# A change to a kernel

A Trainium2 kernel in Tile for eight cores. Each change is traced through the code before it is run; then its result is given, and at the end why.

## The kernel

This version passes the check below.

~~~python
from concourse import bass, mybir
F32, BF16, U32 = mybir.dt.float32, mybir.dt.bfloat16, mybir.dt.uint32
A = mybir.AluOpType
ACT = mybir.ActivationFunctionType
AP = bass.AP
def input_shard_spec():
    c = ("core_a", "core_b", "hbm")
    return {"x": (c, None, None), "ctx_1024": (c, None, None)}
NT, NS, H, E8, FI = 100, 361, 256, 8, 1024
P, L = 12, 32
W = NT + 2 * (P - 1)
BIG = 1.0e30
def view(t, p0, n, off, dims):
    b = t[p0 : p0 + n]
    return AP(b.tensor, b.offset + off, [list(b.ap[0])] + [list(d) for d in dims])
def kernel(tc, ins, outs):
    nc = tc.nc
    x_in, ctx_in, out = ins["x"], ins["ctx_1024"], outs[0]
    g1_in, b1_in = ins["L0_ffn_ln1_g"], ins["L0_ffn_ln1_b"]
    g2_in, b2_in = ins["L0_ffn_ln2_g"], ins["L0_ffn_ln2_b"]
    aw_in, gw_in = ins["L0_ffn_attn_w"], ins["L0_ffn_gate_w"]
    wg_in, wu_in, wd_in = ins["L0_ffn_gate_proj"], ins["L0_ffn_up_proj"], ins["L0_ffn_down_proj"]
    V, S, G, PE = nc.vector, nc.scalar, nc.gpsimd, nc.tensor
    from contextlib import ExitStack
    with tc.manual_schedule(), ExitStack() as st, ExitStack() as s1:
        sb = st.enter_context(tc.tile_pool(name="sb", bufs=1))
        psM = st.enter_context(tc.psum_pool(name="psM", bufs=3))
        psD = st.enter_context(tc.psum_pool(name="psD", bufs=1))
        sw = s1.enter_context(tc.tile_pool(name="sw", bufs=1))
        wn = s1.enter_context(tc.tile_pool(name="wn", bufs=3))
        rot = s1.enter_context(tc.tile_pool(name="rot", bufs=3))
        psT = s1.enter_context(tc.psum_pool(name="psT", bufs=2))
        psU = s1.enter_context(tc.psum_pool(name="psU", bufs=1))
        xb = sb.tile([NT, H], BF16, name="xb")
        nc.sync.dma_start(out=xb[:], in_=x_in[0])
        cb = sb.tile([128, 3, H], BF16, name="cb")
        nc.scalar.dma_start(out=cb[:, 0:2, :], in_=ctx_in[0, 0:256, :].rearrange("(m r) d -> r m d", r=128))
        G.memset(cb[96:128, 2, :], 0.0)
        nc.sync.dma_start(out=cb[0 : NS - 256, 2, :], in_=ctx_in[0, 256:NS, :])
        jb = sb.tile([128, 512], BF16, name="jb")
        V.memset(jb[:], 0.0)
        pd = psD.tile([128, 512], F32, name="pd")
        def spin(n, w=512):
            for _ in range(n):
                PE.matmul(pd[:, 0:w], lhsT=jb[:, 0:128], rhs=jb[:, 0:w], start=True, stop=True)
        idb = sb.tile([128, 128], BF16, name="idb")
        fib = sb.tile([128, 128], BF16, name="fib")
        idf = sb.tile([128, 128], F32, name="idf")
        for t_, base, step in ((idb, 0, -1), (fib, -127, 1), (idf, 0, -1)):
            V.memset(t_[:], 0.0)
            G.affine_select(out=t_[:], in_=t_[:], compare_op=A.not_equal, fill=1.0, base=base, pattern=[[step, 128]], channel_multiplier=1)
        eps = sb.tile([128, 2], F32, name="eps")
        V.memset(eps[:, 0:1], 1e-5)
        V.memset(eps[:, 1:2], 1e-10)
        warm = sb.tile([128, 1], F32, name="warm")
        S.activation(out=warm[:], in_=eps[:, 0:1], func=ACT.Sqrt)
        ones = sb.tile([128, 128], F32, name="ones")
        V.memset(ones[:], 1.0)
        c256 = sb.tile([1, 128], F32, name="c256")
        V.memset(c256[:], 256.0)
        Sd = sw.tile([128, 6, W], F32, name="Sd")
        G.memset(Sd[:], BIG)
        R = sw.tile([64, L + 1, W + 1], F32, name="R")
        V.memset(R[:, :, 0:1], BIG)
        for q in (0, 32):
            V.memset(R[q : q + 1, 0, 0:1], 0.0)
        mm = [sb.tile([64, L + 1], F32, name="mm%d" % i) for i in range(2)]
        for t_ in mm:
            V.memset(t_[:, 0:1], 0.0)
        Dd = sw.tile([64, L + 1, W], F32, name="Dd")
        G.memset(Dd[:], BIG)
        gT = sb.tile([128, E8, 2, FI], BF16, name="gT")
        uT = sb.tile([128, E8, 2, FI], BF16, name="uT")
        dT = sb.tile([128, E8, 8, H], BF16, name="dT")
        wts = {}
        def load_weights(i):
            e, n = divmod(i, 3)
            if n < 2:
                wt = wn.tile([128, 8, H], BF16, name="wt")
                nc.sync.dma_start(out=wt[:], in_=(wg_in, wu_in)[n][e].rearrange("(t p) h -> p t h", p=128))
            else:
                wt = wn.tile([128, 2, FI], BF16, name="wd")
                nc.sync.dma_start(out=wt[:], in_=wd_in[e].rearrange("(m p) i -> p m i", p=128))
            wts[i] = wt
        for i in range(2):
            load_weights(i)
        def moments(name, src):
            st6 = sb.tile([NT, 6], F32, name=name + "6")
            mv = sb.tile([NT, 2], F32, name=name + "mv")
            V.bn_stats(out=st6[:], in_=src)
            V.bn_aggr(out=mv[:], in_=st6[:])
            return mv
        def normed(name, src, mv, rs):
            o = sb.tile([NT, H], F32, name=name)
            V.tensor_scalar(out=o[:], in0=src, scalar1=mv[:, 0:1], scalar2=rs, op0=A.subtract, op1=A.mult)
            return o
        NP = 384
        aa = sb.tile([128, 3], F32, name="aa")
        junk = sw.tile([128, 2, H], F32, name="junk")
        cT = sw.tile([128, 2, 2, NP], F32, name="cT")
        xT = sb.tile([128, 2, NT], F32, name="xT")
        bb = sb.tile([1, NT], F32, name="bb")
        arow = sb.tile([1, NS], F32, name="arow")
        mv0 = moments("l0", xb[:])
        r0 = sb.tile([NT, 2], F32, name="r0")
        S.activation(out=r0[:, 0:1], in_=mv0[:, 1:2], func=ACT.Sqrt, bias=eps[0:NT, 0:1])
        V.scalar_tensor_tensor(out=junk[0 : NS - 256, 0, :], in0=cb[0 : NS - 256, 2, :], scalar=1.0, in1=cb[0 : NS - 256, 2, :], op0=A.mult, op1=A.mult, accum_out=aa[0 : NS - 256, 2:3])
        V.reciprocal(out=r0[:, 0:1], in_=r0[:, 0:1])
        xl = normed("xl", xb[:], mv0, r0[:, 0:1])
        V.tensor_scalar(out=r0[:, 1:2], in0=mv0[:, 1:2], scalar1=r0[:, 0:1], scalar2=r0[:, 0:1], op0=A.mult, op1=A.mult)
        S.activation(out=junk[:, 1, :], in_=cb[:, 1, :], func=ACT.Square, accum_out=aa[:, 1:2])
        spin(5)
        pn = psT.tile([128, 8, 128], BF16, name="ps")
        pa = psM.tile([128, 512], F32, name="pm")
        pb = psM.tile([128, 512], F32, name="pm")
        def forward(m):
            for k in range(2):
                PE.transpose(pn[:, 2 * m + k, :], cb[:, m, k * 128 : (k + 1) * 128], idb[:])
        def backward(m, c0, c1, dst, d0):
            n = min(128, NS - 128 * m)
            for k in range(2):
                PE.matmul(dst(k, d0, d0 + c1 - c0), lhsT=cb[0:n, m, k * 128 : (k + 1) * 128], rhs=fib[0:n, 128 - n + c0 : 128 - n + c1], start=True, stop=True)
        def on_a(k, a, b):
            return pa[:, 128 * k + a : 128 * k + b]
        def on_b(k, a, b):
            return pb[:, 256 * k + a : 256 * k + b]
        forward(0)
        backward(2, 0, 105, on_a, 0)
        backward(1, 0, 23, on_a, 105)
        S.copy(out=cT[:, 0, :, 0:128], in_=pn[:, 0:2, :])
        S.copy(out=cT[:, 1, :, 0:128], in_=pa[:, 0:256].rearrange("p (k c) -> p k c", k=2))
        forward(1)
        forward(2)
        backward(1, 23, 128, on_b, 0)
        backward(0, 0, 128, on_b, 105)
        ps = psM.tile([128, 512], F32, name="pm")
        for k in range(2):
            PE.transpose(ps[:, k * NT : (k + 1) * NT], xl[:, k * 128 : (k + 1) * 128], idf[0:NT, 0:NT])
        PE.transpose(ps[0:1, 2 * NT : 3 * NT], r0[:, 1:2], idf[0:NT, 0:NT])
        V.tensor_scalar(out=xT[:].rearrange("p k c -> p (k c)"), in0=ps[:, 0 : 2 * NT], scalar1=-2.0, scalar2=None, op0=A.mult)
        V.tensor_copy(out=bb[:], in_=ps[0:1, 2 * NT : 3 * NT])
        S.activation(out=junk[:, 1, :], in_=cb[:, 0, :], func=ACT.Square, accum_out=aa[:, 0:1])
        ps = psM.tile([128, 512], F32, name="pm")
        for m in (2, 1, 0):
            n = min(128, NS - 128 * m)
            PE.transpose(ps[0:1, 128 * m : 128 * m + n], aa[0:n, m : m + 1], idf[0:n, 0:n])
        S.copy(out=arow[:], in_=view(ps, 0, 1, NS - 1, [[-1, NS]]))
        S.copy(out=cT[:, 0, :, 128:NP], in_=pn[:, 2:6, :].rearrange("p (m k) c -> p k m c", k=2))
        S.copy(out=cT[:, 1, :, 128:NS], in_=pb[:].rearrange("p (k c) -> p k c", k=2)[:, :, 0 : NS - 128])
        for m in range(3):
            n = min(128, NS - 128 * m)
            nq = -(-n // 32)
            sc = aa[0:n, m : m + 1]
            pf = psM.tile([128, 512], F32, name="pm")
            pr = psM.tile([128, 512], F32, name="pm")
            for dr, ps in ((0, pf), (1, pr)):
                for k in range(2):
                    PE.matmul(ps[0:n, 0:NT], lhsT=cT[:, dr, k, 128 * m : 128 * m + n], rhs=xT[:, k, :], start=(k == 0), stop=False)
                PE.matmul(ps[0:n, 0:NT], lhsT=c256[:, 0:n], rhs=bb[:], start=False, stop=(dr == 0))
                if dr == 1:
                    PE.matmul(ps[0:n, 0:NT], lhsT=arow[:, 128 * m : 128 * m + n], rhs=ones[0:1, 0:NT], start=False, stop=True)
            d2 = rot.tile([128, NT], F32, name="d2")
            if m == 2:
                S.activation(out=d2[0:n, :], in_=pf[0:n, 0:NT], func=ACT.Relu, bias=sc)
            else:
                V.tensor_scalar(out=d2[0:n, :], in0=pf[0:n, 0:NT], scalar1=sc, scalar2=0.0, op0=A.add, op1=A.max)
            for q in range(nq):
                p = 4 * m + q
                w = min(32, n - 32 * q)
                S.activation(out=Sd[32 * q : 32 * q + w, m, 2 * p : 2 * p + NT], in_=d2[32 * q : 32 * q + w, :], func=ACT.Sqrt)
            for q in range(nq):
                p = 4 * m + q
                w = min(32, n - 32 * q)
                dst, src = Sd[32 * q : 32 * q + w, 3 + m, 2 * p : 2 * p + NT], view(pr, 32 * q, w, NT - 1, [[-1, NT]])
                if m == 2:
                    S.activation(out=dst, in_=src, func=ACT.Relu)
                else:
                    V.tensor_scalar(out=dst, in0=src, scalar1=0.0, scalar2=None, op0=A.max)
            S.activation(out=Sd[0:n, 3 + m, 8 * m : 8 * m + 106], in_=Sd[0:n, 3 + m, 8 * m : 8 * m + 106], func=ACT.Sqrt)
            for dr in range(2):
                (nc.sync, nc.scalar)[dr].dma_start(out=Dd[32 * dr + 4 * m : 32 * dr + 4 * m + 4, 1 : L + 1, 8 * m : W], in_=Sd[:, 3 * dr + m, 8 * m : W])
        awn = sw.tile([128, 2, H], BF16, name="awn")
        G.dma_start(out=awn[:], in_=aw_in.rearrange("(m r) d -> r m d", r=128))
        gb = sb.tile([128, 4, 2], BF16, name="gb")
        for n, a in enumerate((g1_in, b1_in, g2_in, b2_in)):
            G.dma_start(out=gb[:, n, :], in_=a.rearrange("(k p) -> p k", p=128), allow_slow_non_contiguous=True)
        gwn = sb.tile([8, H], BF16, name="gwn")
        G.dma_start(out=gwn[:], in_=gw_in[:])
        nid = sb.tile([128, 128], F32, name="nid")
        G.memset(nid[:], 0.0)
        G.affine_select(out=nid[:], in_=nid[:], compare_op=A.not_equal, fill=-1.0, base=0, pattern=[[-1, 128]], channel_multiplier=1)
        nan_ = sb.tile([128, 128], F32, name="nan_")
        G.memset(nan_[:], 0.0)
        G.affine_select(out=nan_[:], in_=nan_[:], compare_op=A.not_equal, fill=-1.0, base=-127, pattern=[[1, 128]], channel_multiplier=1)
        MID = 180
        Dg = sb.tile([NT, 2, NT], BF16, name="Dg")
        G.memset(Dg[:], 0.0)
        G.affine_select(out=Dg[:, 0, :], in_=Dg[:, 0, :], compare_op=A.not_equal, fill=float(NS - 1 - MID), base=-2 * (NT - 1), pattern=[[1, NT]], channel_multiplier=1)
        G.affine_select(out=Dg[:, 1, :], in_=Dg[:, 1, :], compare_op=A.not_equal, fill=float(-MID), base=-(NT - 1), pattern=[[1000, NT]], channel_multiplier=1)
        oneb = sb.tile([NT, 128], BF16, name="oneb")
        G.memset(oneb[:], 1.0)
        irow = sb.tile([128, 3], F32, name="irow")
        G.iota(irow[:], pattern=[[128, 3]], base=-MID, channel_multiplier=1, allow_small_or_imprecise_dtypes=True)
        it8 = sb.tile([NT, 8], F32, name="it8")
        G.iota(it8[:], pattern=[[1, 8]], base=0, channel_multiplier=0, allow_small_or_imprecise_dtypes=True)
        ob = sb.tile([128, H], BF16, name="ob")
        G.memset(ob[96:128, :], 0.0)
        gbf = sb.tile([128, 4, 2], F32, name="gbf")
        G.tensor_copy(out=gbf[:], in_=gb[:])
        awT = sb.tile([128, 2, H], F32, name="awT")
        gwT = sb.tile([128, 2, 8], F32, name="gwT")
        b1b = sb.tile([128, 2, NT], F32, name="b1b")
        brow = sb.tile([NT, H], F32, name="brow")
        wg_ = sb.tile([128, 2, H], F32, name="wg_")
        cmean = sb.tile([128, H], F32, name="cmean")
        cn = sb.tile([128, 3, H], BF16, name="cn")
        def small_a():
            ps = psT.tile([128, 8, 128], BF16, name="ps")
            for k in range(2):
                for m in range(2):
                    PE.transpose(ps[:, 2 * k + m, :], awn[:, m, k * 128 : (k + 1) * 128], idb[:])
                PE.transpose(ps[:, 4 + k, 0:8], gwn[:, k * 128 : (k + 1) * 128], idb[0:8, 0:8])
            S.copy(out=awT[:].rearrange("p k c -> p (k c)"), in_=ps[:, 0:4, :].rearrange("p m c -> p (m c)"))
            S.copy(out=gwT[:], in_=ps[:, 4:6, 0:8])
            for k in range(2):
                G.tensor_scalar(out=b1b[:, k, :], in0=ones[:, 0:NT], scalar1=gbf[:, 1, k : k + 1], scalar2=None, op0=A.mult)
            for k in range(2):
                G.tensor_scalar(out=wg_[:, k, :], in0=awT[:, k, :], scalar1=gbf[:, 0, k : k + 1], scalar2=None, op0=A.mult)
            G.tensor_scalar(out=cn[:], in0=cb[:], scalar1=-1.0, scalar2=None, op0=A.mult)
        def small_b():
            ps = psM.tile([128, 512], F32, name="pm")
            for k in range(2):
                PE.matmul(ps[0:NT, 0:H], lhsT=b1b[:, k, :], rhs=awT[:, k, :], start=(k == 0), stop=(k == 1))
            S.copy(out=brow[:], in_=ps[0:NT, 0:H])
            ps = psM.tile([128, 512], F32, name="pm")
            for k in range(2):
                PE.matmul(ps[:, 0:H], lhsT=ones[:], rhs=wg_[:, k, :], start=(k == 0), stop=(k == 1))
            S.mul(out=cmean[:], in_=ps[:, 0:H], mul=1.0 / H)
            for k in range(2):
                G.tensor_tensor(out=wg_[:, k, :], in0=wg_[:, k, :], in1=cmean[:], op=A.subtract)
        def turn(i, hf):
            e, n = divmod(i, 3)
            wt = wts[i]
            ps = psT.tile([128, 8, 128], BF16, name="ps")
            if n < 2:
                for it in range(8):
                    PE.transpose(ps[:, it, :], wt[:, it, hf * 128 : (hf + 1) * 128], idb[:])
                dst = (gT, uT)[n][:, e, hf, :]
            else:
                for it in range(4):
                    for m in range(2):
                        PE.transpose(ps[:, 2 * it + m, :], wt[:, m, (4 * hf + it) * 128 : (4 * hf + it + 1) * 128], idb[:])
                dst = dT[:, e, 4 * hf : 4 * hf + 4, :].rearrange("p i c -> p (i c)")
            S.copy(out=dst, in_=ps[:].rearrange("p m c -> p (m c)"))
        NJ = NT - 1
        U = psU.tile([128, 1024], F32, name="U")
        UL, UD = 512 - NS, 512
        for b in range(2):
            PE.matmul(U[0:NJ, 512 * b : 512 * b + 512], lhsT=jb[:, 0:NJ], rhs=jb[:], start=True, stop=False)
        Rm = sw.tile([128, 6, 106], F32, name="Rm")
        Ru = sw.tile([128, 6, NJ], F32, name="Ru")
        up = [31] + list(range(31))
        def crossings(dr, m, a, w, last):
            t = 3 * dr + m
            for b in range(2):
                if dr == 0:
                    o = 128 * m + a
                    n2 = min(w, NS - b - o)
                    rhs = nid[a : a + w, a : a + n2]
                else:
                    o = NS - 128 * m - a - w - b
                    cut = max(-o, 0)
                    o += cut
                    n2 = w - cut
                    rhs = nan_[a : a + w, 128 - a - w + cut : 128 - a]
                o += (UL, UD)[b]
                PE.matmul(U[0:NJ, o : o + n2], lhsT=Ru[a : a + w, t, :], rhs=rhs, start=False, stop=last)
        for c in range(W):
            if c >= 2:
                V.stream_shuffle(out=Dd[:, 0, c : c + 1], in_=R[:, L, c - 1 : c], mask=up)
            mt = mm[c % 2]
            V.tensor_tensor(out=mt[:, 1 : L + 1], in0=R[:, 1 : L + 1, c], in1=R[:, 0:L, c], op=A.min)
            V.tensor_tensor_scan(out=R[:, :, c + 1], data0=mt[:], data1=Dd[:, :, c], initial=BIG, op0=A.min, op1=A.add)
            if c == 0:
                small_a()
            if c == 4:
                small_b()
            if c % 2 == 0 and c < 96:
                i, hf = divmod(c // 2, 2)
                if hf == 0 and i + 2 < 24:
                    load_weights(i + 2)
                turn(i, hf)
            for m in range(2):
                if c != 105 + 8 * m:
                    continue
                nc_ = 106
                for dr in range(2):
                    nc.sync.dma_start(out=Rm[:, 3 * dr + m, 0:nc_], in_=R[32 * dr + 4 * m : 32 * dr + 4 * m + 4, 1 : L + 1, 1 + 8 * m : 1 + 8 * m + nc_])
                for q in range(4):
                    G.tensor_copy(out=Ru[32 * q : 32 * q + 32, m, :], in_=Rm[32 * q : 32 * q + 32, m, 2 * q : 2 * q + NJ])
                    S.copy(out=Ru[32 * q : 32 * q + 32, 3 + m, :], in_=view(Rm, 32 * q, 32, (3 + m) * 106 + 2 * q + NJ - 1, [[-1, NJ]]))
                for dr in range(2):
                    crossings(dr, m, 0, 128, False)
            if c >= 115 and c % 2 == 1:
                p = (c - 99) // 2
                q, w = p - 8, min(32, NS - 32 * p)
                nc.sync.dma_start(out=Ru[32 * q : 32 * q + w, 2, :], in_=R[p : p + 1, 1 : w + 1, 1 + 2 * p : 1 + 2 * p + NJ])
                nc.sync.dma_start(out=Rm[32 * q : 32 * q + w, 5, 0:NJ], in_=R[32 + p : 33 + p, 1 : w + 1, 1 + 2 * p : 1 + 2 * p + NJ])
        for a, w in ((0, 96), (96, 9)):
            V.tensor_copy(out=Ru[a : a + w, 5, :], in_=view(Rm, a, w, 5 * 106 + NJ - 1, [[-1, NJ]]))
            for dr in range(2):
                crossings(dr, 2, a, w, a > 0 and dr == 1)
        ux = sb.tile([NJ, 8], F32, name="ux")
        ui = sb.tile([NJ, 8], U32, name="ui")
        Uall = U[0:NJ, UL : UD + NS - 1]
        V.max(out=ux[:], in_=Uall)
        V.max_index(out=ui[:], in_max=ux[:], in_values=Uall)
        qf = sb.tile([NJ, 4], F32, name="qf")
        for n in range(2):
            V.tensor_scalar(out=qf[:, n : n + 1], in0=ui[:, 0:1], scalar1=float(NS), scalar2=float(n - NS), op0=A.is_ge, op1=A.mult)
        for n in range(2):
            V.scalar_tensor_tensor(out=qf[:, 2 + n : 3 + n], in0=qf[:, n : n + 1], scalar=float(-MID), in1=ui[:, 0:1], op0=A.add, op1=A.add)
        for n in range(2):
            V.tensor_scalar(out=Dg[0:NJ, n, n : n + NJ], in0=idb[0:NJ, 0:NJ], scalar1=qf[:, 2 + n : 3 + n], scalar2=None, op0=A.mult)
        ps = psM.tile([128, 512], F32, name="pm")
        PE.matmul(ps[:, 0 : 2 * NT], lhsT=oneb[:], rhs=Dg[:].rearrange("p a b -> p (a b)"), start=True, stop=True)
        mk = sb.tile([128, 2, 3, NT], BF16, name="mk")
        for n, op in ((0, A.is_ge), (1, A.is_gt)):
            V.tensor_tensor(out=mk[:, n], in0=view(ps, 0, 128, n * NT, [[0, 3], [1, NT]]), in1=view(irow, 0, 128, 0, [[1, 3], [0, NT]]), op=op)
        ps = psM.tile([128, 512], F32, name="pm")
        for n, src in ((0, cb), (1, cn)):
            for m in range(3):
                PE.matmul(ps[0:NT, 0:H], lhsT=mk[:, n, m, :], rhs=src[:, m, :], start=(n == 0 and m == 0), stop=(n == 1 and m == 2))
        x1 = sb.tile([NT, H], F32, name="x1")
        V.tensor_tensor(out=x1[:], in0=ps[0:NT, 0:H], in1=xb[:], op=A.add)
        s1.close()
        rot = st.enter_context(tc.tile_pool(name="rot2", bufs=3))
        psG = st.enter_context(tc.psum_pool(name="psG", bufs=2))
        def transposed(src):
            ps = psM.tile([128, 512], F32, name="pm")
            for k in range(2):
                PE.transpose(ps[:, k * NT : (k + 1) * NT], src[:, k * 128 : (k + 1) * 128], idf[0:NT, 0:NT])
            return ps
        ps = transposed(x1[:])
        x1T = sb.tile([128, 2, NT], F32, name="x1T")
        S.copy(out=x1T[:].rearrange("p k c -> p (k c)"), in_=ps[:, 0 : 2 * NT])
        mv1 = moments("l1", x1[:])
        r1 = sb.tile([NT, 2], F32, name="r1")
        S.activation(out=r1[:, 0:1], in_=mv1[:, 1:2], func=ACT.Sqrt, bias=eps[0:NT, 0:1])
        S.activation(out=r1[:, 1:2], in_=mv1[:, 1:2], func=ACT.Sqrt, bias=eps[0:NT, 1:2], scale=1.0 + 1e-5)
        V.reciprocal(out=r1[:], in_=r1[:])
        xn = normed("xn", x1[:], mv1, r1[:, 0:1])
        V.tensor_tensor(out=xn[:], in0=xn[:], in1=brow[:], op=A.add)
        ps = psM.tile([128, 512], F32, name="pm")
        for k in range(2):
            PE.matmul(ps[0:NT, 0:H], lhsT=x1T[:, k, :], rhs=wg_[:, k, :], start=(k == 0), stop=(k == 1))
        h = sb.tile([NT, H], F32, name="h")
        V.scalar_tensor_tensor(out=h[:], in0=ps[0:NT, 0:H], scalar=r1[:, 1:2], in1=xn[:], op0=A.mult, op1=A.add)
        mv3 = moments("l3", h[:])
        r3 = sb.tile([NT, 2], F32, name="r3")
        S.activation(out=r3[:, 0:1], in_=mv3[:, 1:2], func=ACT.Sqrt, bias=eps[0:NT, 0:1])
        S.activation(out=warm[0:NT, :], in_=r3[:, 0:1], func=ACT.Silu)
        V.reciprocal(out=r3[:, 1:2], in_=r3[:, 0:1])
        ps = transposed(normed("zn", h[:], mv3, r3[:, 1:2]))
        tb = sb.tile([128, 2, NT], BF16, name="tb")
        tT = sb.tile([128, 2, NT], F32, name="tT")
        for o in (tb, tT):
            for k in range(2):
                src = ps[:, k * NT : (k + 1) * NT]
                if k == 0:
                    V.tensor_scalar(out=o[:, k, :], in0=src, scalar1=gbf[:, 2, k : k + 1], scalar2=gbf[:, 3, k : k + 1], op0=A.mult, op1=A.add)
                else:
                    S.activation(out=o[:, k, :], in_=src, func=ACT.Identity, scale=gbf[:, 2, k : k + 1], bias=gbf[:, 3, k : k + 1])
        ps = psM.tile([128, 512], F32, name="pm")
        for k in range(2):
            PE.matmul(ps[0:NT, 0:8], lhsT=tT[:, k, :], rhs=gwT[:, k, :], start=(k == 0), stop=(k == 1))
        lg = sb.tile([NT, 8], F32, name="lg")
        V.tensor_copy(out=lg[:], in_=ps[0:NT, 0:8])
        mx = sb.tile([NT, 8], F32, name="mx")
        mi = sb.tile([NT, 8], U32, name="mi")
        V.max_with_indices(out_max=mx[:], out_indices=mi[:], in_=lg[:])
        mif = sb.tile([NT, 8], F32, name="mif")
        V.tensor_copy(out=mif[:], in_=mi[:])
        dv = sb.tile([NT, 1], F32, name="dv")
        th = sb.tile([NT, 1], F32, name="th")
        w12 = sb.tile([NT, 2], F32, name="w12")
        V.tensor_tensor(out=dv[:], in0=mx[:, 0:1], in1=mx[:, 1:2], op=A.subtract)
        S.activation(out=th[:], in_=dv[:], func=ACT.Tanh, scale=0.5)
        V.tensor_scalar(out=w12[:, 0:1], in0=th[:], scalar1=0.5, scalar2=0.5, op0=A.mult, op1=A.add)
        V.tensor_scalar(out=w12[:, 1:2], in0=th[:], scalar1=-0.5, scalar2=0.5, op0=A.mult, op1=A.add)
        c1 = sb.tile([NT, 8], F32, name="c1")
        c2 = sb.tile([NT, 8], F32, name="c2")
        comb = sb.tile([NT, 8], F32, name="comb")
        for i, c in enumerate((c1, c2)):
            V.tensor_scalar(out=c[:], in0=it8[:], scalar1=mif[:, i : i + 1], scalar2=w12[:, i : i + 1], op0=A.is_equal, op1=A.mult)
        V.tensor_tensor(out=comb[:], in0=c1[:], in1=c2[:], op=A.add)
        acc = sb.tile([NT, H], F32, name="acc")
        V.tensor_tensor(out=acc[:], in0=x1[:], in1=h[:], op=A.add)
        ats, pgs = {}, {}
        def expand(e, hf):
            if hf == 0:
                ats[e] = rot.tile([128, 8, NT], BF16, name="at")
            pg = psG.tile([128, 4, NT], F32, name="pg")
            pu = psG.tile([128, 4, NT], F32, name="pu")
            for dst, src in ((pg, gT), (pu, uT)):
                for i in range(4):
                    it = 4 * hf + i
                    for k in range(2):
                        PE.matmul(dst[:, i, :], lhsT=src[:, e, k, it * 128 : (it + 1) * 128], rhs=tb[:, k, :], start=(k == 0), stop=(k == 1))
            sg = rot.tile([128, 4, NT], BF16, name="sg")
            S.activation(out=sg[:], in_=pg[:], func=ACT.Silu)
            V.tensor_tensor(out=ats[e][:, 4 * hf : 4 * hf + 4, :], in0=pu[:], in1=sg[:], op=A.mult)
        def contract(e):
            po = psM.tile([128, 512], F32, name="pm")
            for it in range(8):
                PE.matmul(po[0:NT, 0:H], lhsT=ats[e][:, it, :], rhs=dT[:, e, it, :], start=(it == 0), stop=(it == 7))
            V.scalar_tensor_tensor(out=acc[:] if e < E8 - 1 else ob[0:NT, :], in0=po[0:NT, 0:H], scalar=comb[:, e : e + 1], in1=acc[:], op0=A.mult, op1=A.add)
        for e in range(E8):
            expand(e, 0)
            if e > 0:
                contract(e - 1)
            expand(e, 1)
        contract(E8 - 1)
        every = sb.tile([128, E8, H], BF16, name="every")
        with tc.collective(replica_groups=[list(range(8))], shared_outs=[every[:]], sems=1) as cc:
            (recv,) = cc.sems
            cc.remote_dma_broadcast_einops(every[:], ob[:], remote_sem=recv, repeat="R p f -> S p R f")
            cc.wait_inc(recv, 16, acquire=[every[:]])
        nc.sync.dma_start(out=out.rearrange("b t h -> t b h"), in_=every[0:NT])
~~~

## The check

Each version is built for the chip and then run in the instruction-level simulator with its race detector on. The run must end, and the outputs must be finite and agree with the reference within bounds. A version can fail by a data race, a semaphore race, a deadlock, NaN or inf, wrong values, a read of memory that it has not written, or a refusal by the build. The simulator fills memory that was never written with NaN and refuses most reads of bytes that still belong to an earlier tile. Tile gives a tile its slot at its first write; tiles of one tag take their slots in the order in which the code first writes them, while other ready work may be reordered; a deadlock over slots is found when the kernel is built.

## Change 1, to the kernel above

~~~diff
--- before.py
+++ after.py
@@ -56,8 +56,12 @@
         S.activation(out=warm[:], in_=eps[:, 0:1], func=ACT.Sqrt)
         ones = sb.tile([128, 128], F32, name="ones")
         V.memset(ones[:], 1.0)
-        c256 = sb.tile([1, 128], F32, name="c256")
-        V.memset(c256[:], 256.0)
+        rw = sw.tile([33, NS], F32, name="rw")
+        bb = sw.tile([33, NT], F32, name="bb")
+        V.memset(rw[:], 0.0)
+        V.memset(rw[32:33, :], 256.0)
+        V.memset(bb[:], 0.0)
+        V.memset(bb[0:1, :], 1.0)
         Sd = sw.tile([128, 6, W], F32, name="Sd")
         G.memset(Sd[:], BIG)
         R = sw.tile([64, L + 1, W + 1], F32, name="R")
@@ -99,16 +103,14 @@
         junk = sw.tile([128, 2, H], F32, name="junk")
         cT = sw.tile([128, 2, 2, NP], F32, name="cT")
         xT = sb.tile([128, 2, NT], F32, name="xT")
-        bb = sb.tile([1, NT], F32, name="bb")
-        arow = sb.tile([1, NS], F32, name="arow")
         mv0 = moments("l0", xb[:])
         r0 = sb.tile([NT, 2], F32, name="r0")
         S.activation(out=r0[:, 0:1], in_=mv0[:, 1:2], func=ACT.Sqrt, bias=eps[0:NT, 0:1])
-        V.scalar_tensor_tensor(out=junk[0 : NS - 256, 0, :], in0=cb[0 : NS - 256, 2, :], scalar=1.0, in1=cb[0 : NS - 256, 2, :], op0=A.mult, op1=A.mult, accum_out=aa[0 : NS - 256, 2:3])
+        S.activation(out=junk[:, 1, :], in_=cb[:, 1, :], func=ACT.Square, accum_out=aa[:, 1:2])
         V.reciprocal(out=r0[:, 0:1], in_=r0[:, 0:1])
         xl = normed("xl", xb[:], mv0, r0[:, 0:1])
         V.tensor_scalar(out=r0[:, 1:2], in0=mv0[:, 1:2], scalar1=r0[:, 0:1], scalar2=r0[:, 0:1], op0=A.mult, op1=A.mult)
-        S.activation(out=junk[:, 1, :], in_=cb[:, 1, :], func=ACT.Square, accum_out=aa[:, 1:2])
+        V.scalar_tensor_tensor(out=junk[0 : NS - 256, 0, :], in0=cb[0 : NS - 256, 2, :], scalar=1.0, in1=cb[0 : NS - 256, 2, :], op0=A.mult, op1=A.mult, accum_out=aa[0 : NS - 256, 2:3])
         spin(5)
         pn = psT.tile([128, 8, 128], BF16, name="ps")
         pa = psM.tile([128, 512], F32, name="pm")
@@ -129,8 +131,6 @@
         backward(1, 0, 23, on_a, 105)
         S.copy(out=cT[:, 0, :, 0:128], in_=pn[:, 0:2, :])
         S.copy(out=cT[:, 1, :, 0:128], in_=pa[:, 0:256].rearrange("p (k c) -> p k c", k=2))
-        forward(1)
-        forward(2)
         backward(1, 23, 128, on_b, 0)
         backward(0, 0, 128, on_b, 105)
         ps = psM.tile([128, 512], F32, name="pm")
@@ -138,13 +138,15 @@
             PE.transpose(ps[:, k * NT : (k + 1) * NT], xl[:, k * 128 : (k + 1) * 128], idf[0:NT, 0:NT])
         PE.transpose(ps[0:1, 2 * NT : 3 * NT], r0[:, 1:2], idf[0:NT, 0:NT])
         V.tensor_scalar(out=xT[:].rearrange("p k c -> p (k c)"), in0=ps[:, 0 : 2 * NT], scalar1=-2.0, scalar2=None, op0=A.mult)
-        V.tensor_copy(out=bb[:], in_=ps[0:1, 2 * NT : 3 * NT])
+        V.tensor_copy(out=bb[32:33, :], in_=ps[0:1, 2 * NT : 3 * NT])
         S.activation(out=junk[:, 1, :], in_=cb[:, 0, :], func=ACT.Square, accum_out=aa[:, 0:1])
-        ps = psM.tile([128, 512], F32, name="pm")
+        ps = pd
         for m in (2, 1, 0):
             n = min(128, NS - 128 * m)
             PE.transpose(ps[0:1, 128 * m : 128 * m + n], aa[0:n, m : m + 1], idf[0:n, 0:n])
-        S.copy(out=arow[:], in_=view(ps, 0, 1, NS - 1, [[-1, NS]]))
+        S.copy(out=rw[0:1, :], in_=view(ps, 0, 1, NS - 1, [[-1, NS]]))
+        forward(1)
+        forward(2)
         S.copy(out=cT[:, 0, :, 128:NP], in_=pn[:, 2:6, :].rearrange("p (m k) c -> p k m c", k=2))
         S.copy(out=cT[:, 1, :, 128:NS], in_=pb[:].rearrange("p (k c) -> p k c", k=2)[:, :, 0 : NS - 128])
         for m in range(3):
@@ -156,9 +158,8 @@
             for dr, ps in ((0, pf), (1, pr)):
                 for k in range(2):
                     PE.matmul(ps[0:n, 0:NT], lhsT=cT[:, dr, k, 128 * m : 128 * m + n], rhs=xT[:, k, :], start=(k == 0), stop=False)
-                PE.matmul(ps[0:n, 0:NT], lhsT=c256[:, 0:n], rhs=bb[:], start=False, stop=(dr == 0))
-                if dr == 1:
-                    PE.matmul(ps[0:n, 0:NT], lhsT=arow[:, 128 * m : 128 * m + n], rhs=ones[0:1, 0:NT], start=False, stop=True)
+                q = 32 * (1 - dr)
+                PE.matmul(ps[0:n, 0:NT], lhsT=rw[q:33, 128 * m : 128 * m + n], rhs=bb[q:33, :], start=False, stop=True)
             d2 = rot.tile([128, NT], F32, name="d2")
             if m == 2:
                 S.activation(out=d2[0:n, :], in_=pf[0:n, 0:NT], func=ACT.Relu, bias=sc)
@@ -186,21 +187,21 @@
             G.dma_start(out=gb[:, n, :], in_=a.rearrange("(k p) -> p k", p=128), allow_slow_non_contiguous=True)
         gwn = sb.tile([8, H], BF16, name="gwn")
         G.dma_start(out=gwn[:], in_=gw_in[:])
-        nid = sb.tile([128, 128], F32, name="nid")
-        G.memset(nid[:], 0.0)
-        G.affine_select(out=nid[:], in_=nid[:], compare_op=A.not_equal, fill=-1.0, base=0, pattern=[[-1, 128]], channel_multiplier=1)
-        nan_ = sb.tile([128, 128], F32, name="nan_")
-        G.memset(nan_[:], 0.0)
-        G.affine_select(out=nan_[:], in_=nan_[:], compare_op=A.not_equal, fill=-1.0, base=-127, pattern=[[1, 128]], channel_multiplier=1)
-        MID = 180
-        Dg = sb.tile([NT, 2, NT], BF16, name="Dg")
-        G.memset(Dg[:], 0.0)
-        G.affine_select(out=Dg[:, 0, :], in_=Dg[:, 0, :], compare_op=A.not_equal, fill=float(NS - 1 - MID), base=-2 * (NT - 1), pattern=[[1, NT]], channel_multiplier=1)
-        G.affine_select(out=Dg[:, 1, :], in_=Dg[:, 1, :], compare_op=A.not_equal, fill=float(-MID), base=-(NT - 1), pattern=[[1000, NT]], channel_multiplier=1)
-        oneb = sb.tile([NT, 128], BF16, name="oneb")
-        G.memset(oneb[:], 1.0)
+        nid = sw.tile([128, 128, 2], F32, name="nid")
+        nan_ = sw.tile([128, 128, 2], F32, name="nan_")
+        for t_, base, step in ((nid, 0, -1), (nan_, -127, 1)):
+            G.memset(t_[:], 0.0)
+            G.affine_select(out=t_[:], in_=t_[:], compare_op=A.not_equal, fill=-1.0, base=base, pattern=[[step, 128], [0, 2]], channel_multiplier=1)
+        nid, nan_ = (t_[:].rearrange("p c b -> p (c b)") for t_ in (nid, nan_))
+        NJ = NT - 1
+        Dg = sb.tile([NT, NT + 1], F32, name="Dg")
+        DgC = sb.tile([NT, NT + 1], F32, name="DgC")
+        for t_ in (Dg, DgC):
+            G.memset(t_[:], 0.0)
+        G.affine_select(out=Dg[:], in_=Dg[:], compare_op=A.not_equal, fill=-1.0, base=-NJ, pattern=[[1000, NT + 1]], channel_multiplier=1)
+        G.affine_select(out=Dg[:], in_=Dg[:], compare_op=A.not_equal, fill=float(2 * NS - 2), base=-NJ - NT, pattern=[[1, NT + 1]], channel_multiplier=1)
         irow = sb.tile([128, 3], F32, name="irow")
-        G.iota(irow[:], pattern=[[128, 3]], base=-MID, channel_multiplier=1, allow_small_or_imprecise_dtypes=True)
+        G.iota(irow[:], pattern=[[256, 3]], base=0, channel_multiplier=2, allow_small_or_imprecise_dtypes=True)
         it8 = sb.tile([NT, 8], F32, name="it8")
         G.iota(it8[:], pattern=[[1, 8]], base=0, channel_multiplier=0, allow_small_or_imprecise_dtypes=True)
         ob = sb.tile([128, H], BF16, name="ob")
@@ -213,7 +214,6 @@
         brow = sb.tile([NT, H], F32, name="brow")
         wg_ = sb.tile([128, 2, H], F32, name="wg_")
         cmean = sb.tile([128, H], F32, name="cmean")
-        cn = sb.tile([128, 3, H], BF16, name="cn")
         def small_a():
             ps = psT.tile([128, 8, 128], BF16, name="ps")
             for k in range(2):
@@ -226,7 +226,6 @@
                 G.tensor_scalar(out=b1b[:, k, :], in0=ones[:, 0:NT], scalar1=gbf[:, 1, k : k + 1], scalar2=None, op0=A.mult)
             for k in range(2):
                 G.tensor_scalar(out=wg_[:, k, :], in0=awT[:, k, :], scalar1=gbf[:, 0, k : k + 1], scalar2=None, op0=A.mult)
-            G.tensor_scalar(out=cn[:], in0=cb[:], scalar1=-1.0, scalar2=None, op0=A.mult)
         def small_b():
             ps = psM.tile([128, 512], F32, name="pm")
             for k in range(2):
@@ -252,29 +251,26 @@
                         PE.transpose(ps[:, 2 * it + m, :], wt[:, m, (4 * hf + it) * 128 : (4 * hf + it + 1) * 128], idb[:])
                 dst = dT[:, e, 4 * hf : 4 * hf + 4, :].rearrange("p i c -> p (i c)")
             S.copy(out=dst, in_=ps[:].rearrange("p m c -> p (m c)"))
-        NJ = NT - 1
         U = psU.tile([128, 1024], F32, name="U")
-        UL, UD = 512 - NS, 512
+        UN = 2 * NS - 1
+        CE, CH = 2 * (NS - 10 * L) - 1, 2 * 10 * L
         for b in range(2):
             PE.matmul(U[0:NJ, 512 * b : 512 * b + 512], lhsT=jb[:, 0:NJ], rhs=jb[:], start=True, stop=False)
-        Rm = sw.tile([128, 6, 106], F32, name="Rm")
-        Ru = sw.tile([128, 6, NJ], F32, name="Ru")
+        Rm = sw.tile([128, 4, 106], F32, name="Rm")
+        Ru = sw.tile([128, 4, NJ], F32, name="Ru")
         up = [31] + list(range(31))
-        def crossings(dr, m, a, w, last):
-            t = 3 * dr + m
-            for b in range(2):
-                if dr == 0:
-                    o = 128 * m + a
-                    n2 = min(w, NS - b - o)
-                    rhs = nid[a : a + w, a : a + n2]
-                else:
-                    o = NS - 128 * m - a - w - b
-                    cut = max(-o, 0)
-                    o += cut
-                    n2 = w - cut
-                    rhs = nan_[a : a + w, 128 - a - w + cut : 128 - a]
-                o += (UL, UD)[b]
-                PE.matmul(U[0:NJ, o : o + n2], lhsT=Ru[a : a + w, t, :], rhs=rhs, start=False, stop=last)
+        def crossings(lhsT, rhs, o, last=False):
+            n = rhs.shape[1]
+            for lo, hi, to in ((0, CE, UN - CE), (CE, CE + 512, 0), (CE + 512, UN, 512)):
+                a, e = max(o, lo), min(o + n, hi)
+                if a < e:
+                    PE.matmul(U[0:NJ, a - lo + to : e - lo + to], lhsT=lhsT, rhs=rhs[:, a - o : e - o], start=False, stop=last)
+        EL = [(8, 2, 32), (10, 1, 32), (11, 1, NS - 11 * L)]
+        Em = [sw.tile([2 * g * w, NJ + 2 * g - 2], F32, name="Em%d" % i) for i, (p, g, w) in enumerate(EL)]
+        Eu = [sw.tile([2 * g * w, NJ], F32, name="Eu%d" % i) for i, (p, g, w) in enumerate(EL)]
+        ce = sb.tile([NJ, 4, 8], F32, name="ce")
+        cu = sb.tile([NJ, 2, 8], U32, name="cu")
+        Ucen, Uedge = U[0:NJ, 0 : CH - CE], U[0:NJ, CH - CE : UN]
         for c in range(W):
             if c >= 2:
                 V.stream_shuffle(out=Dd[:, 0, c : c + 1], in_=R[:, L, c - 1 : c], mask=up)
@@ -293,44 +289,59 @@
             for m in range(2):
                 if c != 105 + 8 * m:
                     continue
-                nc_ = 106
                 for dr in range(2):
-                    nc.sync.dma_start(out=Rm[:, 3 * dr + m, 0:nc_], in_=R[32 * dr + 4 * m : 32 * dr + 4 * m + 4, 1 : L + 1, 1 + 8 * m : 1 + 8 * m + nc_])
+                    nc.sync.dma_start(out=Rm[:, 2 * dr + m, :], in_=R[32 * dr + 4 * m : 32 * dr + 4 * m + 4, 1 : L + 1, 1 + 8 * m : 107 + 8 * m])
                 for q in range(4):
                     G.tensor_copy(out=Ru[32 * q : 32 * q + 32, m, :], in_=Rm[32 * q : 32 * q + 32, m, 2 * q : 2 * q + NJ])
-                    S.copy(out=Ru[32 * q : 32 * q + 32, 3 + m, :], in_=view(Rm, 32 * q, 32, (3 + m) * 106 + 2 * q + NJ - 1, [[-1, NJ]]))
-                for dr in range(2):
-                    crossings(dr, m, 0, 128, False)
-            if c >= 115 and c % 2 == 1:
-                p = (c - 99) // 2
-                q, w = p - 8, min(32, NS - 32 * p)
-                nc.sync.dma_start(out=Ru[32 * q : 32 * q + w, 2, :], in_=R[p : p + 1, 1 : w + 1, 1 + 2 * p : 1 + 2 * p + NJ])
-                nc.sync.dma_start(out=Rm[32 * q : 32 * q + w, 5, 0:NJ], in_=R[32 + p : 33 + p, 1 : w + 1, 1 + 2 * p : 1 + 2 * p + NJ])
-        for a, w in ((0, 96), (96, 9)):
-            V.tensor_copy(out=Ru[a : a + w, 5, :], in_=view(Rm, a, w, 5 * 106 + NJ - 1, [[-1, NJ]]))
-            for dr in range(2):
-                crossings(dr, 2, a, w, a > 0 and dr == 1)
-        ux = sb.tile([NJ, 8], F32, name="ux")
-        ui = sb.tile([NJ, 8], U32, name="ui")
-        Uall = U[0:NJ, UL : UD + NS - 1]
-        V.max(out=ux[:], in_=Uall)
-        V.max_index(out=ui[:], in_max=ux[:], in_values=Uall)
-        qf = sb.tile([NJ, 4], F32, name="qf")
-        for n in range(2):
-            V.tensor_scalar(out=qf[:, n : n + 1], in0=ui[:, 0:1], scalar1=float(NS), scalar2=float(n - NS), op0=A.is_ge, op1=A.mult)
-        for n in range(2):
-            V.scalar_tensor_tensor(out=qf[:, 2 + n : 3 + n], in0=qf[:, n : n + 1], scalar=float(-MID), in1=ui[:, 0:1], op0=A.add, op1=A.add)
-        for n in range(2):
-            V.tensor_scalar(out=Dg[0:NJ, n, n : n + NJ], in0=idb[0:NJ, 0:NJ], scalar1=qf[:, 2 + n : 3 + n], scalar2=None, op0=A.mult)
+                    S.copy(out=Ru[32 * q : 32 * q + 32, 2 + m, :], in_=view(Rm, 32 * q, 32, (2 + m) * 106 + 2 * q + NJ - 1, [[-1, NJ]]))
+                crossings(Ru[:, m, :], nid, 256 * m)
+                crossings(Ru[:, 2 + m, :], nan_, 2 * (NS - 128 * m - 128) - 1)
+            for i, (p, g, w) in enumerate(EL):
+                if c == NT - 1 + 2 * (p + g - 1):
+                    def lanes(p0, n, step):
+                        r = R[p0 : p0 + 1, 1:2, 1 + 2 * p : 2 + 2 * p]
+                        return AP(r.tensor, r.offset, [[step * r.ap[0][0], n], [W + 1, w], [1, NJ + 2 * g - 2]])
+                    if g == 1:
+                        nc.sync.dma_start(out=Em[i][:], in_=lanes(p, 2, 32))
+                    else:
+                        for dr in (1, 0):
+                            nc.sync.dma_start(out=Em[i][64 * dr : 64 * dr + 64, :], in_=lanes(32 * dr + p, 2, 1))
+            if c >= W - 24:
+                PE.matmul(pd[0 : L + 1, 0:256], lhsT=R[0:64, :, c], rhs=nid[0:64, :], start=True, stop=True)
+        spin(2)
+        for q in range(2):
+            S.copy(out=Eu[0][32 * q : 32 * q + 32, :], in_=Em[0][32 * q : 32 * q + 32, 2 * q : 2 * q + NJ])
+            V.tensor_copy(out=Eu[0][64 + 32 * q : 96 + 32 * q, :], in_=view(Em[0], 64 + 32 * q, 32, 2 * q + NJ - 1, [[-1, NJ]]))
+        crossings(Eu[0][0:64, :], nid[0:64, 0:128], 512)
+        crossings(Eu[0][64:128, :], nan_[64:128, 0:128], 2 * (NS - 320) - 1)
+        V.max(out=ce[:, 0, :], in_=Ucen)
+        V.max_index(out=cu[:, 0, :], in_max=ce[:, 0, :], in_values=Ucen)
+        V.tensor_scalar(out=ce[:, 2, 0:1], in0=cu[:, 0, 0:1], scalar1=float(CE), scalar2=None, op0=A.add)
+        V.tensor_scalar(out=DgC[0:NJ, 1:NT], in0=idf[0:NJ, 0:NJ], scalar1=ce[:, 2, 0:1], scalar2=None, op0=A.mult)
+        S.copy(out=Eu[1][32:64, :], in_=view(Em[1], 32, 32, NJ - 1, [[-1, NJ]]))
+        crossings(Em[1][0:32, :], nid[0:32, 0:64], 640)
+        crossings(Eu[1][32:64, :], nan_[32:64, 128:192], 2 * (NS - 352) - 1)
+        S.copy(out=Eu[2][:], in_=view(Em[2], 0, 18, NJ - 1, [[-1, NJ]]))
+        crossings(Em[2][:], nid[0:18, 0:18], 704)
+        crossings(Eu[2][:], nan_[0:18, 221:238], 0, True)
+        V.max(out=ce[:, 1, :], in_=Uedge)
+        V.max_index(out=cu[:, 1, :], in_max=ce[:, 1, :], in_values=Uedge)
+        V.tensor_tensor(out=ce[:, 2, 1:2], in0=ce[:, 1, 0:1], in1=ce[:, 0, 0:1], op=A.is_gt)
+        V.tensor_scalar(out=ce[:, 2, 2:3], in0=cu[:, 1, 0:1], scalar1=float(UN - CH), scalar2=float(-UN), op0=A.is_ge, op1=A.mult)
+        V.tensor_scalar(out=ce[:, 2, 3:4], in0=cu[:, 1, 0:1], scalar1=ce[:, 2, 0:1], scalar2=float(CH), op0=A.subtract, op1=A.add)
+        V.tensor_scalar(out=ce[:, 2, 4:5], in0=ce[:, 2, 2:3], scalar1=ce[:, 2, 3:4], scalar2=ce[:, 2, 1:2], op0=A.add, op1=A.mult)
+        V.scalar_tensor_tensor(out=Dg[0:NJ, 1:NT], in0=idf[0:NJ, 0:NJ], scalar=ce[:, 2, 4:5], in1=DgC[0:NJ, 1:NT], op0=A.mult, op1=A.add)
+        spin(4)
         ps = psM.tile([128, 512], F32, name="pm")
-        PE.matmul(ps[:, 0 : 2 * NT], lhsT=oneb[:], rhs=Dg[:].rearrange("p a b -> p (a b)"), start=True, stop=True)
+        PE.matmul(ps[:, 0 : NT + 1], lhsT=ones[0:NT, :], rhs=Dg[:], start=True, stop=True)
+        spin(2)
         mk = sb.tile([128, 2, 3, NT], BF16, name="mk")
-        for n, op in ((0, A.is_ge), (1, A.is_gt)):
-            V.tensor_tensor(out=mk[:, n], in0=view(ps, 0, 128, n * NT, [[0, 3], [1, NT]]), in1=view(irow, 0, 128, 0, [[1, 3], [0, NT]]), op=op)
-        ps = psM.tile([128, 512], F32, name="pm")
-        for n, src in ((0, cb), (1, cn)):
-            for m in range(3):
-                PE.matmul(ps[0:NT, 0:H], lhsT=mk[:, n, m, :], rhs=src[:, m, :], start=(n == 0 and m == 0), stop=(n == 1 and m == 2))
+        V.tensor_tensor(out=mk[:, 1], in0=view(ps, 0, 128, 0, [[0, 3], [1, NT]]), in1=view(irow, 0, 128, 0, [[1, 3], [0, NT]]), op=A.is_gt)
+        pe = psM.tile([128, 512], F32, name="pm")
+        for m in range(3):
+            V.scalar_tensor_tensor(out=mk[:, 0, m, :], in0=ps[:, 1 : NT + 1], scalar=irow[:, m : m + 1], in1=mk[:, 1, m, :], op0=A.is_ge, op1=A.subtract)
+            PE.matmul(pe[0:NT, 0:H], lhsT=mk[:, 0, m, :], rhs=cb[:, m, :], start=(m == 0), stop=(m == 2))
+        ps = pe
         x1 = sb.tile([NT, H], F32, name="x1")
         V.tensor_tensor(out=x1[:], in0=ps[0:NT, 0:H], in1=xb[:], op=A.add)
         s1.close()
@@ -341,6 +352,7 @@
             for k in range(2):
                 PE.transpose(ps[:, k * NT : (k + 1) * NT], src[:, k * 128 : (k + 1) * 128], idf[0:NT, 0:NT])
             return ps
+        spin(1)
         ps = transposed(x1[:])
         x1T = sb.tile([128, 2, NT], F32, name="x1T")
         S.copy(out=x1T[:].rearrange("p k c -> p (k c)"), in_=ps[:, 0 : 2 * NT])
@@ -361,19 +373,42 @@
         S.activation(out=r3[:, 0:1], in_=mv3[:, 1:2], func=ACT.Sqrt, bias=eps[0:NT, 0:1])
         S.activation(out=warm[0:NT, :], in_=r3[:, 0:1], func=ACT.Silu)
         V.reciprocal(out=r3[:, 1:2], in_=r3[:, 0:1])
-        ps = transposed(normed("zn", h[:], mv3, r3[:, 1:2]))
+        zn = normed("zn", h[:], mv3, r3[:, 1:2])
+        spin(6)
+        zt = []
+        for k in range(2):
+            ps = psM.tile([128, 512], F32, name="pm")
+            PE.transpose(ps[:, 0:NT], zn[:, k * 128 : (k + 1) * 128], idf[0:NT, 0:NT])
+            zt.append(ps[:, 0:NT])
         tb = sb.tile([128, 2, NT], BF16, name="tb")
         tT = sb.tile([128, 2, NT], F32, name="tT")
         for o in (tb, tT):
-            for k in range(2):
-                src = ps[:, k * NT : (k + 1) * NT]
-                if k == 0:
-                    V.tensor_scalar(out=o[:, k, :], in0=src, scalar1=gbf[:, 2, k : k + 1], scalar2=gbf[:, 3, k : k + 1], op0=A.mult, op1=A.add)
-                else:
-                    S.activation(out=o[:, k, :], in_=src, func=ACT.Identity, scale=gbf[:, 2, k : k + 1], bias=gbf[:, 3, k : k + 1])
+            V.tensor_scalar(out=o[:, 0, :], in0=zt[0], scalar1=gbf[:, 2, 0:1], scalar2=gbf[:, 3, 0:1], op0=A.mult, op1=A.add)
+            S.activation(out=o[:, 1, :], in_=zt[1], func=ACT.Identity, scale=gbf[:, 2, 1:2], bias=gbf[:, 3, 1:2])
+        ats = {}
+        def expand(e, hf):
+            if hf == 0:
+                ats[e] = rot.tile([128, 8, NT], BF16, name="at")
+            pg = psG.tile([128, 4, NT], F32, name="pg")
+            pu = psG.tile([128, 4, NT], F32, name="pu")
+            for dst, src in ((pg, gT), (pu, uT)):
+                for i in range(4):
+                    it = 4 * hf + i
+                    for k in range(2):
+                        PE.matmul(dst[:, i, :], lhsT=src[:, e, k, it * 128 : (it + 1) * 128], rhs=tb[:, k, :], start=(k == 0), stop=(k == 1))
+            sg = rot.tile([128, 4, NT], BF16, name="sg")
+            S.activation(out=sg[:], in_=pg[:], func=ACT.Silu)
+            V.tensor_tensor(out=ats[e][:, 4 * hf : 4 * hf + 4, :], in0=pu[:], in1=sg[:], op=A.mult)
+        def contract(e):
+            po = psM.tile([128, 512], F32, name="pm")
+            for it in range(8):
+                PE.matmul(po[0:NT, 0:H], lhsT=ats[e][:, it, :], rhs=dT[:, e, it, :], start=(it == 0), stop=(it == 7))
+            V.scalar_tensor_tensor(out=acc[:] if e < E8 - 1 else ob[0:NT, :], in0=po[0:NT, 0:H], scalar=comb[:, e : e + 1], in1=acc[:], op0=A.mult, op1=A.add)
+        expand(0, 0)
         ps = psM.tile([128, 512], F32, name="pm")
         for k in range(2):
             PE.matmul(ps[0:NT, 0:8], lhsT=tT[:, k, :], rhs=gwT[:, k, :], start=(k == 0), stop=(k == 1))
+        expand(0, 1)
         lg = sb.tile([NT, 8], F32, name="lg")
         V.tensor_copy(out=lg[:], in_=ps[0:NT, 0:8])
         mx = sb.tile([NT, 8], F32, name="mx")
@@ -396,29 +431,9 @@
         V.tensor_tensor(out=comb[:], in0=c1[:], in1=c2[:], op=A.add)
         acc = sb.tile([NT, H], F32, name="acc")
         V.tensor_tensor(out=acc[:], in0=x1[:], in1=h[:], op=A.add)
-        ats, pgs = {}, {}
-        def expand(e, hf):
-            if hf == 0:
-                ats[e] = rot.tile([128, 8, NT], BF16, name="at")
-            pg = psG.tile([128, 4, NT], F32, name="pg")
-            pu = psG.tile([128, 4, NT], F32, name="pu")
-            for dst, src in ((pg, gT), (pu, uT)):
-                for i in range(4):
-                    it = 4 * hf + i
-                    for k in range(2):
-                        PE.matmul(dst[:, i, :], lhsT=src[:, e, k, it * 128 : (it + 1) * 128], rhs=tb[:, k, :], start=(k == 0), stop=(k == 1))
-            sg = rot.tile([128, 4, NT], BF16, name="sg")
-            S.activation(out=sg[:], in_=pg[:], func=ACT.Silu)
-            V.tensor_tensor(out=ats[e][:, 4 * hf : 4 * hf + 4, :], in0=pu[:], in1=sg[:], op=A.mult)
-        def contract(e):
-            po = psM.tile([128, 512], F32, name="pm")
-            for it in range(8):
-                PE.matmul(po[0:NT, 0:H], lhsT=ats[e][:, it, :], rhs=dT[:, e, it, :], start=(it == 0), stop=(it == 7))
-            V.scalar_tensor_tensor(out=acc[:] if e < E8 - 1 else ob[0:NT, :], in0=po[0:NT, 0:H], scalar=comb[:, e : e + 1], in1=acc[:], op0=A.mult, op1=A.add)
-        for e in range(E8):
+        for e in range(1, E8):
             expand(e, 0)
-            if e > 0:
-                contract(e - 1)
+            contract(e - 1)
             expand(e, 1)
         contract(E8 - 1)
         every = sb.tile([128, E8, H], BF16, name="every")
~~~

### Trace

1. Hunks in order.
- Constants: `c256` goes; `rw` [33,361] and `bb` [33,100] appear in `sw`, filled by V.
- Prologue: two square sums swap places; `arow` and the old `bb` go.
- `forward(1)`, `forward(2)` move down; the `aa` transposes go to `pd`; results go to `rw[0:1]` and `bb[32:33]`.
- Distance: one closing matmul, K=1 at partition 32 or K=33 at partition 0.
- GpSimd constants: `nid`, `nan_` become [128,128,2] in `sw`; `Dg`, `DgC` are F32 [100,101]; `irow` holds 2s; `oneb`, `cn`, `MID` go.
- `U` is re-laid with interleaved indices; `Rm`, `Ru` shrink to 4; `Em`, `Eu`, `ce`, `cu` are new.
- Loop and tail: edge DMAs, dummy matmuls into `pd`, split maximum, new mask.
- FFN: `zn` is transposed into two psM tiles; `expand(0,·)` comes earlier.

2. `rw`/`bb`. Rows 1..31 are zeroed in both. For dr=0, q=32: row 32 alone, 256·bb. For dr=1, q=0: rows 0..32 give arow·1 + 0 + 256·bb. These match the removed terms. All 33 rows are memset before use, and V starts at partitions 0 and 32 only. The `start=(k == 0)` matmul precedes and `stop=True` closes both. Both operands start at the same partition.

3. `ps = pd`: does a later spin overwrite the sums before they are read? `S.copy(out=rw[0:1, :], in_=view(ps, 0, 1, NS - 1, ...))` is traced before every later write of `pd`, so Tile orders it. The view reads columns 360 down to 0; the transposes write 0..360. `pn` columns 2..5 are still written before the copy that reads them. psM now goes pa, pb, ps, pf: pf takes pa's slot, whose reader was issued earlier. Closed.

4. Interleaved `U`. CE = 2·41−1 = 81, CH = 640, UN = 721. Index 0..80 goes to column 640..720, 81..592 to 0..511, 593..720 to 512..639. No piece crosses column 512. Forward state s feeds 2s and 2s+1; backward state s feeds 2s−1 and 2s.
- Backward m=0: s from 233, o=465, 465+256=721. m=1: o=209.
- `Eu[0][64:128]`: row 64+k has its −1 at column 63−k; state 104−k = 41+(63−k), o=81. Correct.
- `Eu[1][32:64]`: row 32+k at 95−k; the slice starts at 64; state 40−k = 9+31−k, o=17. Correct.
- `Eu[2]`: row 9+k at 118−k, doubled 236−2k. The slice 221:238 starts at state 0's second copy, which is index 0. Rows 0..8 have their −1 at doubled columns 238 and up, outside the slice.
- `Em[2]` forward: rows 0..8 at 704..721, clipped at 721; rows 9..17 have zeros in columns 0..17.

5. Edge DMAs. i=0 fires at c=117, reads R columns 17..117; column 118 is already written. i=1 at c=119 reads 21..119. i=2 at c=121 reads 23..121, partitions 11 and 43, 9 rows. Dim 0 steps one partition for i=0 and 32 partitions for i=1 and i=2, and later dims stay in the row, which fits the DMA rule in the Trainium skill's page "DMA: Bandwidth & Descriptors". Counts: 2·32·101=64·101 per pair of lanes for i=0; 2·9·99=18·99. `Eu[0]` reads columns 2q..2q+98, at most 100 of 101. Only `Eu[1][32:64]` is written, and only that is read.

6. Dummy matmul `PE.matmul(pd[0 : L + 1, 0:256], lhsT=R[0:64, :, c], ...)` for c=98..121. Column c was written by the scan of trip c−1 on all 64 partitions and 33 rows. Is any value infinite? Each cell is at most its left neighbour plus 1e30, so about 1.2e32 at most; times −1 or 0 it stays finite. Nothing reads the product.

7. Is the centre complete at the first `V.max`? `Ucen` is columns 0..558, indices 81..639. Pending matmuls cover 640..703, 17..80, 704..720 and 0..16. None lies inside. Index 639 takes forward 319 and backward 320; index 81 takes forward 40 and backward 41; all are issued. The written bits were set by the two zero matmuls over both banks with `start=True`, so later matmuls add.

8. Edge arithmetic. Edge position e: 0..80 is index 640+e, 81..161 is e−81. The code gives e−centre+640, minus 721 if e≥81, times the edge-wins flag, plus the centre from `DgC`. Right. `Dg` row 99 holds −1 in column 0 and 720 in column 100; the only solutions of p+1000c=99 and p+c=199 are those cells. The ones matmul over 100 rows yields bounds −1, b0..b98, 720.

9. Mask. `mk[:,1]` is lo > 2s; `mk[:,0]` is (hi ≥ 2s) − that. An even bound 2s puts s in both queries; an odd bound 2s+1 splits s and s+1. Padding state 361 has 722 > 720, excluded. Each V instruction has one PSUM input. Values 0 and 1 are exact in BF16, and a single matmul group replaces the `cb`/`cn` pair.

10. Row tiles in one bank. `crossings(Eu[0][0:64], ...)` writes bank 0 columns 431..511, then bank 1; `crossings(Eu[0][64:128], ...)` writes bank 0 columns 0..127 from rows 64..127. Later `Em[1][0:32]` writes bank 1 columns 559..622, and `Eu[1][32:64]` writes bank 1 columns 657..720 from rows 32..63, directly after it. The Trainium skill's page "PSUM — Partial Sum Buffer" says that different row tiles may not access one bank at the same time, and Tile gives two TensorE instructions queue order only. Is this met? The second pair needs `Eu[1]`, a ScalarE copy that may well finish while PE waits for the maxima to leave bank 1, so on the chip the two could run together. The columns are disjoint, so no byte is written twice; only a detector that models row-tile concurrency would object. Whether the check does so is not shown. This stays open.

11. Space, in bytes with 32-byte rounding: `sb` about 127392, `sw` about 54272, `wn` 24576, `rot` 1248; total 207488 against about 212,800. It fits. PSUM: 3+1+2+2 = 8 banks, and later 3+1+4 = 8.

12. Tail. `zt` uses two psM slots; the logits take the third, whose reader (`h`) is earlier. `expand(0, 0)` and `expand(0, 1)` use both slots of `pg` and `pu`; `contract` runs only after `acc` and `comb` exist. `jb` and `pd` outlive `s1.close()`. No removed name (`cn`, `oneb`, `qf`, `arow`, `pgs`) is read later.

13. Weighing. Index algebra, first writes, slots and space all close. The riskiest new access is the row-tile pair of step 10, a possible bank conflict, with disjoint columns and PE queue order in its favour. The forecast is a pass, with a data-race report as the main alternative.

Verdict before the run: it passes the check (chance of passing: 66 in 100).

### Result

The version failed with a data race.

~~~text
concourse.bass_interp.WorkerRaceCondition: Worker process crashed during simulation: 1 (exit code 1), 2 (exit code 1), 3 (exit code 1), 4 (exit code 1), 5 (exit code 1), 6 (exit code 1), 7 (exit code 1), 8 (exit code 1)
Worker 1 raised bass_rust.PsumBankConflict: PSUM bank conflict (core 0): PE WRITE(U_335) and the earlier PE WRITE(U_335) both use PSUM bank 6, partitions 0-31, and nothing orders them: the earlier instruction is PE instruction #885 and engine PE is only synchronized with PE instructions through #850. PSUM collision: two Tensor Engine matmuls from different row tiles (stationary operands at SBUF partitions 0 and 64, tiling mode 64x128) write the same PSUM bank quadrant (partitions 0-98 and 0-98) without ordering. The PE array runs different row tiles of one tiling mode concurrently; on trn2 thi [cut]
Prior Instruction I-1319 :  PE Matmult wait:S[Activation_88]>=91 out=[dt.float32@U_335_set+431:[[1024, 99], [1, 81]]] in=[dt.float32@nid_301_set:[[256, 64], [1, 81]], dt.float32@Eu0_343_set:[[99, 64], [1, 99]]] start_tensor_calc=False stop_tensor_calc=False tile_size=(64, 128) tile_position=(0, 0)  layer=timed_kernel
Current Instruction I-1321 :  PE Matmult wait:S[DVE_88]>=400 out=[dt.float32@U_335_set:[[1024, 99], [1, 128]]] in=[dt.float32@nan__302_set+16384:[[256, 64], [1, 128]], dt.float32@Eu0_343_set+6336:[[99, 64], [1, 99]]] start_tensor_calc=False stop_tensor_calc=False tile_size=(64, 128) tile_position=(64, 0)  update:S[PE_88]++1 layer=timed_kernel
Prior Instruction Traceback:
File "kernel.py", line 315, in kernel
crossings(Eu[0][0:64, :], nid[0:64, 0:128], 512)
File "kernel.py", line 267, in crossings
PE.matmul(U[0:NJ, a - lo + to : e - lo + to], lhsT=lhsT, rhs=rhs[:, a - o : e - o], start=False, stop=last)
~~~

## Trying a fix

Step 10 found it: instruction I-1319 (rows 0-63) and I-1321 (rows 64-127) of `Eu[0]` both write U's first bank, number 6. The `Eu[1]` pair in bank 1 has the same slip, also against `Em[2]`. Every U matmul needs its row tile to start at partition 0.

~~~diff
--- before.py
+++ after.py
@@ -313,13 +313,13 @@
             S.copy(out=Eu[0][32 * q : 32 * q + 32, :], in_=Em[0][32 * q : 32 * q + 32, 2 * q : 2 * q + NJ])
             V.tensor_copy(out=Eu[0][64 + 32 * q : 96 + 32 * q, :], in_=view(Em[0], 64 + 32 * q, 32, 2 * q + NJ - 1, [[-1, NJ]]))
-        crossings(Eu[0][0:64, :], nid[0:64, 0:128], 512)
-        crossings(Eu[0][64:128, :], nan_[64:128, 0:128], 2 * (NS - 320) - 1)
+        crossings(Eu[0][:], nid[:, 0:128], 512)
+        crossings(Eu[0][:], nan_[:, 0:128], 2 * (NS - 320) - 1)
         V.max(out=ce[:, 0, :], in_=Ucen)
         V.max_index(out=cu[:, 0, :], in_max=ce[:, 0, :], in_values=Ucen)
         V.tensor_scalar(out=ce[:, 2, 0:1], in0=cu[:, 0, 0:1], scalar1=float(CE), scalar2=None, op0=A.add)
         V.tensor_scalar(out=DgC[0:NJ, 1:NT], in0=idf[0:NJ, 0:NJ], scalar1=ce[:, 2, 0:1], scalar2=None, op0=A.mult)
-        S.copy(out=Eu[1][32:64, :], in_=view(Em[1], 32, 32, NJ - 1, [[-1, NJ]]))
-        crossings(Em[1][0:32, :], nid[0:32, 0:64], 640)
-        crossings(Eu[1][32:64, :], nan_[32:64, 128:192], 2 * (NS - 352) - 1)
+        S.copy(out=Eu[1][:], in_=view(Em[1], 0, 64, NJ - 1, [[-1, NJ]]))
+        crossings(Em[1][:], nid[0:64, 0:64], 640)
+        crossings(Eu[1][:], nan_[0:64, 128:192], 2 * (NS - 352) - 1)
         S.copy(out=Eu[2][:], in_=view(Em[2], 0, 18, NJ - 1, [[-1, NJ]]))
         crossings(Em[2][:], nid[0:18, 0:18], 704)
~~~

All U matmuls now start at partition 0. The added rows meet zeros: `nid` rows 64..127 in columns 0..127, `nan_` rows 0..63 there, `nid` rows 32..63 in 0..63, `nan_` rows 0..31 in 128..191. The added data are written and finite, so sums are unchanged. Space is unchanged. The remaining risk is a second fault that the first report hid, or a conflict rule between 64-row and 32-row modes; neither looks likely. Chance of passing: 82 in 100.

The patched version stopped with an error in the simulator.

~~~text
concourse.bass_interp.WorkerFailure: Worker process crashed during simulation: 1 (exit code 1), 2 (exit code 1), 3 (exit code 1), 4 (exit code 1), 5 (exit code 1), 6 (exit code 1), 7 (exit code 1), 8 (exit code 1)
Worker 1 raised RuntimeError: Attempt to read from psum tensor U_335 but that data is in the middle of an accumulation group.
(The other workers' errors are in this exception's `raised`, and on stderr.)
~~~

### A second try, on top of the first

The row-tile report is gone, and a fault it hid shows: a read of `U_335` in the middle of an accumulation group. Both banks open with `start=True, stop=False`, and only the final `Eu[2]` call stops, in bank 1. The first `V.max` reads `Ucen`, columns 0..558, so bank 0 and 47 columns of bank 1, before any stop. The base kernel stopped 9 and 8 columns, one run per bank, before its whole read, so a stop likely closes a bank. Stopping bank 1 early would let later sums follow a stop. With `CH = CE + 512` = 593, `Ucen` is exactly bank 0 and `Uedge` lies in bank 1. Bank 0's last matmul, index 81..208 from `Eu[0]` backward, can then stop it alone.

~~~diff
--- before.py
+++ after.py
@@ -254,5 +254,6 @@
         U = psU.tile([128, 1024], F32, name="U")
         UN = 2 * NS - 1
-        CE, CH = 2 * (NS - 10 * L) - 1, 2 * 10 * L
+        CE = 2 * (NS - 10 * L) - 1
+        CH = CE + 512
         for b in range(2):
             PE.matmul(U[0:NJ, 512 * b : 512 * b + 512], lhsT=jb[:, 0:NJ], rhs=jb[:], start=True, stop=False)
@@ -314,5 +315,5 @@
             V.tensor_copy(out=Eu[0][64 + 32 * q : 96 + 32 * q, :], in_=view(Em[0], 64 + 32 * q, 32, 2 * q + NJ - 1, [[-1, NJ]]))
         crossings(Eu[0][:], nid[:, 0:128], 512)
-        crossings(Eu[0][:], nan_[:, 0:128], 2 * (NS - 320) - 1)
+        crossings(Eu[0][:], nan_[:, 0:128], 2 * (NS - 320) - 1, True)
         V.max(out=ce[:, 0, :], in_=Ucen)
         V.max_index(out=cu[:, 0, :], in_max=ce[:, 0, :], in_values=Ucen)
~~~

Bank 0 holds index 81..592, complete and stopped before the first maximum; later matmuls write only bank 1, which `Eu[2]` stops before the second. Edge position e maps to 593+e below 128 and to e-128 above, which the lines with `CH` and `UN - CH` already compute. Sizes do not change. The risk is a stop tracked by column rather than by bank, against the base kernel's evidence, or another hidden fault further on. Chance of passing: 86 in 100.

The patched version passed the check.

The runs confirm that the row-tile report and then the open-group report are gone; no chip ran the patched version. The patch cures the row-tile fault. Each `Eu[0]` matmul now waits for both halves, and 47 columns move from the first maximum to the second. "Every U matmul needs its row tile to start at partition 0" is too strong: the base kernel had one at partition 96. No run tested the `Em[1]`/`Eu[1]` hunk alone.

## Why change 1 failed

The deciding rule is in the message and in the Trainium skill's page "PSUM — Partial Sum Buffer": different row tiles may not access one bank at once, and software must order them. In the base kernel the operands of 96 rows and of 9 rows likely ran in different tiling modes.

The second rule is the check's: a read of `U` needs its accumulation group stopped first. The same page measures no effect of the last-matmul flag on hardware and allows a synchronised read of a partial sum, so this part of the patch satisfies the check's accounting rather than a need of the chip.

On a chip. The row-tile fault is likely harmful too. The skill page measures error 1004 from four columns upward. For the named pair, the first call's 47-column piece in the next bank lies between and may narrow the overlap (not run); the `Em[1]`/`Eu[1]` pair has nothing between.

The trace in hindsight. Step 10 met the cause, with the right columns, then left it open: "only a detector that models row-tile concurrency would object. Whether the check does so is not shown". The check runs with a race detector on and counts a data race as a failure, and the skill page that step 10 cited says that the hardware does not arbitrate and measures the error for two TensorE row tiles.

Step 10 applied the concurrency argument only to the `Em[1]`/`Eu[1]` pair, not to the `Eu[0]` pair that failed first. It also left out `crossings(Em[2][:], nid[0:18, 0:18], 704)`, 18 rows at partition 0, which writes columns 623..639 of the same bank right after the matmul from `Eu[1][32:64]`, so that is likely a third pair of row tiles. Step 13 counted "disjoint columns and PE queue order in its favour"; the rule is by bank and quadrant, and queue order does not keep row tiles apart.

Step 7 asked whether the sums of the centre were complete and whether the written bits were set, and both hold. It did not ask whether a matmul with a stop had come before the first `V.max`; in change 1 none had, in either bank.

To carry over. When a change cuts matmul operands at partitions such as 0 and 64 or 0 and 32, list each one's row tile, tiling mode and output bank; two row tiles of one mode writing the same bank quadrant need an ordering beyond the PE queue, even on disjoint columns. When a read moves ahead of the last matmul, check also that the data it reads is not, as the message puts it, in the middle of an accumulation group; in this kernel each bank read needed its stop first.
